# A change to a kernel

A Trainium2 kernel in raw Bass. Each change is traced through the code before it is run; then its result is given, and at the end why.

## The inputs

The reference program's inputs, by name, type and shape:

~~~text
x: float32 [1024, 512]
src: int32 [16384]
dst: int32 [16384]
L0_gnn_W: float32 [512, 512]
L0_gnn_b: float32 [512]
L0_ffn_router_w: float32 [512, 8]
L0_ffn_router_b: float32 [8]
L0_ffn_w1: float32 [8, 512, 1024]
L0_ffn_b1: float32 [8, 1024]
L0_ffn_wg: float32 [8, 1024, 1024]
L0_ffn_bg: float32 [8, 1024]
L0_ffn_wv: float32 [8, 1024, 1024]
L0_ffn_bv: float32 [8, 1024]
L0_ffn_w2: float32 [8, 1024, 512]
L0_ffn_b2: float32 [8, 512]
L1_gnn_wc: float32 [512, 512]
L1_gnn_wn: float32 [512, 512]
L1_gnn_bias: float32 [512]
L1_ffn_Wr: float32 [512, 8]
L1_ffn_br: float32 [8]
L1_ffn_W1: float32 [8, 512, 256]
L1_ffn_W2: float32 [8, 512, 256]
L1_ffn_W3: float32 [8, 256, 512]
~~~

## The kernel

This version passes the check below. Parts that the changes do not touch are left out, as marked.

~~~python
import concourse.bass as bass
from concourse import mybir
from contextlib import ExitStack
def gnn_moe_two_layer_kernel(
    nc, x, src, dst, gnn0_w, gnn0_b, router0_w, router0_b, w1, b1, wg, bg, wv, bv, w2, b2,
    wc, wn, gnn1_b, router1_w, router1_b, e1_w1, e1_w2, e1_w3, out,
):
    f32, bf16, f16, i32 = mybir.dt.float32, mybir.dt.bfloat16, mybir.dt.float16, mybir.dt.int32
    ALU = mybir.AluOpType
    ACT = mybir.ActivationFunctionType
    AX = mybir.AxisListType.X
    ds = bass.ds
    P = 128
    T, D = x.shape
    NT = T // P
    DK = D // P
    EDGES = src.shape[0]
    CG = 4
    NG = EDGES // (CG * P)
    E, _, H = w1.shape
    HK = H // P
    HALF = 512
    H1 = e1_w1.shape[2]
    HK1 = H1 // P
    SLOTS0 = 2 * T // P + E
    SLOTS1 = T // P + E
    NOH = 2
# ... lines 28 to 33 stand in the diff
            return ctx.enter_context(nc.sbuf_tensor(name, shape, dt))
        def sem(name):
            return ctx.enter_context(nc.semaphore(name))
# ... lines 37 to 51 stand in the diff
            for m in shape:
                n *= m
            words = n if dt in (f32, i32) else n // 2
            v = R[:, at:at + words]
            if dt != f32:
                v = v.bitcast(dt)
            if len(shape) == 2:
                v = v.rearrange("p (a b) -> p a b", a=shape[0])
# ... lines 60 to 73 stand in the diff
        ca_stage = region(2048, 2, T, dt=f16)
        cb_stage = split_flat[:, 0:2 * T].rearrange("p (a s) -> p a s", a=2)
# ... lines 76 to 78 left out
        b1_rows = region(3840, P)[0:E * HK]
        zero_b = region(4352, HALF, dt=bf16)
        edges_i = region(0, 2, CG * P, dt=i32)[0:NG]
        edges_f = region(1024, 2, CG * P)[0:NG]
        W_raw = region(4608, DK, D)
# ... lines 84 to 90 stand in the diff
        upper_b = sb("upper_b", [P, P], bf16)
        ones_f = sb("ones_f", [P, 1])
        eps_t = sb("eps_t", [P, 1])
# ... lines 94 to 99 left out
        before = sb("before", [P, E, E])
        last_tok = sb("last_tok", [P, NT])
        b1T = sb("b1T", [P, E * HK])
# ... lines 103 to 108 stand in the diff
        slot_row = sb("slot_row", [P, SLOTS1 + 1])
        slot_cmp = region(8192, SLOTS1 + 1, E)
        sm = sb("sm", [P, 8, NT])
# ... lines 112 to 119 left out
        rw1_sb = sb("rw1_sb", [P, DK, E])
# ... lines 121 to 127 left out
        nexp = sb("nexp", [P, 3, E])
        dest = sb("dest", [P, 2, NT])
        dest_i = sb("dest_i", [P, 2, NT], i32)
        PS = ctx.enter_context(nc.psum_tensor("PS", [P, 8, HALF], f32))
        dve_own, act_own, pool_own, pe_own = sem("dve_own"), sem("act_own"), sem("pool_own"), sem("pe_own")
        own_count = {}
        def after(eng, own, ins):
# ... lines 135 to 147 stand in the diff
        counts_copied, at_ready = sem("counts_copied"), sem("at_ready")
        cb_made = sem("cb_made")
        counts_out = [sem(f"counts_out{i}") for i in range(2)]
        edge_rows, edge_T_ps, edge_T_sb, span, span_ps, span_cols, span_row, etab_ready = (
            sem(n) for n in "edge_rows edge_T_ps edge_T_sb span span_ps span_cols span_row etab_ready".split())
        wt_ps, wt_sb = sem("wt_ps"), sem("wt_sb")
        with nc.Block() as block:
            @block.sync
# ... lines 156 to 165 stand in the diff
                    sp.dma_start(rb[:, :], rb_dram.rearrange("(a e) -> a e", a=1).broadcast_to([P, E])).then_inc(r_in, 16)
                sp.wait_ge(consts_ready, 1)
                zeros = zero_b.bitcast(f32).rearrange("p (a d) -> p a d", a=1)
                for slots, n in ((slots0_x, SLOTS0), (slots1_x, SLOTS1)):
                    sp.dma_start(slots.rearrange("(p s) d -> p (s d)", p=P).rearrange("p (m c) -> p m c", c=D // 2),
                                 zeros.broadcast_to([P, 2 * n, D // 2])).then_inc(zeros_out, 16)
                for t in range(NT):
                    sp.wait_ge(counts_copied, t + 1)
                    sp.dma_start(counts_d[0, t], ca_stage[:, t % 2, :]).then_inc(counts_out[t % 2], 16)
# ... lines 175 to 183 stand in the diff
            @block.gpsimd
            def _(pool):
                def own(ins):
                    after(pool, pool_own, ins)
                own(nc.gpsimd.memset(ident[:, :], 0.0))
                own(nc.gpsimd.affine_select(out=ident[:, :], in_=ident[:, :], compare_op=ALU.not_equal, fill=1.0,
                                            base=0, pattern=[[-1, P]], channel_multiplier=1))
# ... lines 191 to 230 left out
                def own(ins):
                    after(dve, dve_own, ins)
# ... lines 233 to 320 left out
        def norm_stats(own, act_ready, act_done, wait_tile=None):
# ... lines 322 to 332 left out
        with nc.Block() as block:
            @block.tensor
            def _(pe):
                for i in range(NT):
                    for c in range(NT):
# ... lines 338 to 350 stand in the diff
                    for c in range(NT):
# ... lines 352 to 376 left out
            def _(dve):
                def own(ins):
                    after(dve, dve_own, ins)
# ... lines 380 to 390 left out
                for i in range(NT + 1):
                    if i < NT:
                        nc.vector.tensor_scalar(XN[:, i, :], X[:, i, :], mv[:, i, 0:1], rstd[:, i:i + 1],
                                                ALU.subtract, ALU.mult).then_inc(xn_ready, 1)
                    if i >= 1:
                        dve.wait_ge(xa_ready, i)
                        nc.vector.tensor_tensor(XB[:, i - 1, :], XN[:, i - 1, :], XA[:, i - 1, :],
                                                ALU.subtract).then_inc(xs_ready, 1)
# ... lines 399 to 405 stand in the diff
                                                       PS[:, 4 + i % 2, :], ALU.mult, ALU.add))
                    nc.vector.scalar_tensor_tensor(X[:, i, :], PS[:, 4 + i % 2, :], dinv[:, i:i + 1], X[:, i, :],
                                                   ALU.mult, ALU.add).then_inc(out_done, 1)
            @block.scalar
            def _(act):
                act.wait_ge(stats0, 1)
                nc.scalar.activation(sm[:, 1, :], mv[:, :, 1], ACT.Sqrt, bias=eps_t[:, 0:1]).then_inc(std0, 1)
                act.wait_ge(deg_sb, 1)
                nc.scalar.activation(sm[:, 2, :], sm[:, 0, :], ACT.Sqrt).then_inc(std0, 1)
                for dk in range(DK):
# ... lines 416 to 422 stand in the diff
                for g in range(2 * DK):
                    dk, rh = g // 2, g % 2
                    act.wait_ge(mt_ps, g + 1)
                    nc.scalar.activation(MT[:, dk, rh * HALF:(rh + 1) * HALF], PS[:, 2 + g % 2, :], ACT.Copy,
                                         scale=1.0 / SPLIT).then_inc(mt_sb, 1)
# ... lines 428 to 453 left out
        def transposes_and_logits(pe, r, xnt, r_sb):
            for i in range(NT + 1):
                if i < NT:
                    pe.wait_ge(r.normed, i + 1)
                    if i >= 2:
                        pe.wait_ge(r.xnt_sb, i - 1)
                    for k in range(DK):
                        last = nc.tensor.transpose(PS[:, i % 2, k * P:(k + 1) * P], XN[:, i, k * P:(k + 1) * P],
                                                   ident[:, :])
                    last.then_inc(r.xnt_ps, 1)
                if i >= 1 and r_sb is not None:
                    pe.wait_ge(r.xnt_sb, i)
                    for k in range(DK):
                        last = nc.tensor.matmul(PS[:, 4, (i - 1) * E:i * E], xnt[:, i - 1, k, :], r_sb[:, k, :],
                                                start=(k == 0), stop=(k == DK - 1))
            if r_sb is not None:
                last.then_inc(r.logits_ps, 1)
        def xnt_copies(act, r, xnt):
            for i in range(NT):
                act.wait_ge(r.xnt_ps, i + 1)
                nc.scalar.activation(xnt[:, i, :, :], PS[:, i % 2, :].rearrange("p (k t) -> p k t", k=DK),
                                     ACT.Copy).then_inc(r.xnt_sb, 1)
# ... lines 476 to 513 left out
        def scatter(pool, r, slots, choices):
            pool.wait_ge(r.dest_ready, 1)
            for k in range(choices):
                for i in range(NT):
# ... lines 518 to 544 stand in the diff
                    after(dve, dve_own, ins)
                norm_tiles(own, r0)
                norm_apply(own, dve, r0)
                dve.wait_ge(r_in, 64)
# ... lines 549 to 556 left out
                own(nc.vector.tensor_tensor(rt[:, 0], rt[:, 2], spread(sm[:, 3, :], P, NT, E), ALU.mult))
                top_two(own)
# ... lines 559 to 570 stand in the diff
                transposes_and_logits(pe, r0, XNT, rw_sb)
                positions(pe, r0)
# ... lines 573 to 615 stand in the diff
                pool.dma_start(x_slot, slots0_x[0:P, :]).then_inc(xg_in, 16)
                with pool.Fori(1, total + 1) as s:
                    pool.wait_ge(xtr_ps, s)
                    pool.dma_start(x_slot, slots0_x[ds(s * P, P), :]).then_inc(xg_in, 16)
            @block.tensor
            def _(pe):
                def x_transposes():
# ... lines 623 to 632 stand in the diff
                        at = half * HALF + k * P
                        last = nc.tensor.transpose(PS[:, half, k * P:(k + 1) * P], gated[:, at:at + P], ident[:, :])
                    last.then_inc(gtr_ps, 1)
                pe.wait_ge(xg_in, 16)
# ... lines 637 to 749 stand in the diff
        zeros_ready = sem("zeros_ready")
        cb_ready, cb_ps, parts_ready, ut_part = (sem(n) for n in "cb_ready cb_ps parts_ready ut_part".split())
# ... lines 752 to 754 left out
        with nc.Block() as block:
# ... lines 756 to 769 left out
            def _(dve):
                def own(ins):
                    after(dve, dve_own, ins)
                dve.wait_ge(counts_in, 16)
                nc.vector.tensor_reduce(sm[:, 0, 0:1], CAB[:, NT:2 * NT, :].rearrange("p t s -> p (t s)"), AX, ALU.max,
                                        apply_absolute_value=True).then_inc(cb_ready, 1)
# ... lines 776 to 781 stand in the diff
                                                       ALU.mult, ALU.add))
                    own(nc.vector.scalar_tensor_tensor(X[:, i, :], picked[:, i, 1, :], gate[:, 1, i:i + 1], X[:, i, :],
# ... lines 784 to 844 left out
            def _(act):
# ... lines 846 to 850 left out
                for g in range(2 * DK):
                    dk, rh = g // 2, g % 2
                    act.wait_ge(ut_ps, g + 1)
                    nc.scalar.activation(MT[:, dk, rh * HALF:(rh + 1) * HALF], PS[:, 2 + g % 2, :], ACT.Copy,
                                         scale=1.0 / SPLIT).then_inc(ut_sb, 1)
# ... lines 856 to 858 left out
        with nc.Block() as block:
            r1 = route[1]
# ... lines 861 to 869 stand in the diff
                    after(dve, dve_own, ins)
                norm_tiles(own, r1)
                norm_apply(own, dve, r1)
                dve.wait_ge(r1.logits_ps, 1)
# ... lines 874 to 906 left out
                own(nc.vector.tensor_scalar(expert_of[0:1, :], slot_row[0:1, :], -1.0, None, ALU.add))
            @block.scalar
            def _(act):
                norm_std(act, r1)
                xnt_copies(act, r1, XNT)
                act.wait_ge(r1.exp_in, 1)
                nc.scalar.activation(sm[:, 7, :], sm[:, 6, :], ACT.Exp).then_inc(r1.exp_out, 1)
            @block.tensor
            def _(pe):
                transposes_and_logits(pe, r1, XNT, rw1_sb)
                pe.wait_ge(r1.pairs_ready, 1)
                for i in range(NT):
                    nc.tensor.matmul(PS[:, 5, 0:E], ones_b[:, :], oh_b[:, i, :], start=(i == 0), stop=(i == NT - 1))
                for m, hot in enumerate((oh_b, oh2_b)):
# ... lines 921 to 931 left out
        left = region(5632, H1)
# ... lines 933 to 939 left out
        with nc.Block() as block:
# ... lines 941 to 949 left out
            def _(pool):
                total = pool.value_load(rtab1[0:1, 2 * E:2 * E + 1], min_val=E, max_val=SLOTS1 - 1)
# ... lines 952 to 956 left out
            def _(pe):
# ... lines 958 to 961 left out
                def up(e, s):
                    for k in range(DK):
# ... lines 964 to 971 stand in the diff
                up(0, 0)
                total = pe.value_load(rtab1[0:1, 2 * E:2 * E + 1], min_val=E, max_val=SLOTS1 - 1)
# ... lines 974 to 994 left out
                def xT_copy():
                    nc.vector.tensor_copy(x1T, PS[:, 7, :].rearrange("p (k t) -> p k t", k=DK)).then_inc(x1T_ready, 1)
# ... lines 997 to 1033 left out
                def own(ins):
                    after(dve, dve_own, ins)
# ... lines 1036 to 1069 left out
~~~

## The check

Each version is built for the chip and then run in the instruction-level simulator with its race detector on. The run must end, and the outputs must be finite and agree with the reference within bounds. A version can fail by a data race, a semaphore race, a deadlock, NaN or inf, wrong values, a read of memory that it has not written, or a refusal by the build. The simulator fills memory that was never written with NaN and refuses most reads of bytes that still belong to an earlier tile.

## Change 1, to the kernel above

~~~diff
--- before.py
+++ after.py
@@ -28,6 +28,12 @@
     EPS = 1e-5
     BIG = 1e30
     SPLIT = 2048.0
+    W_UP, H_UP, G_UP = 512.0, 4.0, 1.0 / 16
+    PIECE = 1024
+    W1P, WGP, WVP, W2P = DK * H // PIECE, HK * H // PIECE, HK * H // PIECE, HK * D // PIECE
+    UPP, DOWNP = W1P + WGP, WVP + W2P
+    EP = UPP + DOWNP
+    RING = 4
     ctx = ExitStack()
     with ctx:
         def sb(name, shape, dt=f32):
@@ -37,15 +43,13 @@
         def dram(name, shape, dt=f32):
             return nc.dram_tensor(name, shape, dt, kind="Internal").ap()
         counts_d = dram("edge_counts", [2, NT, P, T], f16)
+        x_saved = dram("x_saved", [T, D])
         slots0_x = dram("slots0_x", [SLOTS0 * P, D])
         slots0_y = dram("slots0_y", [SLOTS0 * P, D])
         slots1_x = dram("slots1_x", [SLOTS1 * P, D])
         slots1_y = dram("slots1_y", [SLOTS1 * P, D])
         X = sb("X", [P, NT, D])
-        w1_sb = sb("w1_sb", [P, 2, DK, H])
-        wg_sb = sb("wg_sb", [P, 2, HK, H])
-        wv_sb = sb("wv_sb", [P, HK, H])
-        w2_sb = sb("w2_sb", [P, HK, D])
+        U = sb("U", [P, 2 * UPP + DOWNP, PIECE])
         R = sb("R", [P, 9216])
         def region(at, *shape, dt=f32):
             n = 1
@@ -60,14 +64,19 @@
             if len(shape) == 3:
                 v = v.rearrange("p (a b c) -> p a b c", a=shape[0], b=shape[1])
             return v
-        half_flat = wg_sb[:, :, :, :].rearrange("p q k h -> p (q k h)").bitcast(f16)
+        U_flat = U[:, :, :].rearrange("p b c -> p (b c)")
+        UH = U[:, :, :].bitcast(f16).rearrange("p b (a c) -> p b a c", a=2)
+        UP0, DOWN, UP1 = 0, UPP, UPP + DOWNP
+        ring = X[:, :, :].rearrange("p i d -> p (i d)").rearrange("p (r c) -> p r c", r=RING)
+        raw0 = U[:, UP1:UP1 + UPP, :]
+        half_flat = U_flat[:, 0:UPP * PIECE].bitcast(f16)
         CAB = half_flat[:, 0:2 * NT * T].rearrange("p (m s) -> p m s", s=T)
-        wv_flat = wv_sb[:, :, :].rearrange("p k h -> p (k h)")
+        wv_flat = U_flat[:, DOWN * PIECE:(DOWN + WVP) * PIECE]
         AT = wv_flat[:, 0:NT * T // 2].bitcast(f16).rearrange("p (t s) -> p t s", t=NT)
         split_flat = wv_flat[:, NT * T // 2:NT * T // 2 + NT * D].bitcast(f16)
         XA = split_flat[:, 0:NT * D].rearrange("p (i d) -> p i d", i=NT)
         XB = split_flat[:, NT * D:2 * NT * D].rearrange("p (i d) -> p i d", i=NT)
-        w2_flat = w2_sb[:, :, :].rearrange("p a b -> p (a b)")
+        w2_flat = U_flat[:, (DOWN + WVP) * PIECE:(DOWN + DOWNP) * PIECE]
         MT = w2_flat.rearrange("p (k t) -> p k t", k=DK)
         XNT = w2_flat.rearrange("p (i k t) -> p i k t", i=NT, k=DK)
         ct_stage = region(0, 2, T)
@@ -84,7 +93,6 @@
         WT = region(6656, DK, D)
         bias_bc = region(8704, D)
         XN = region(0, NT, D)
-        zero_row = X[:, 0, :]
         ident = sb("ident", [P, P])
         iota_h = sb("iota_h", [P, T], f16)
         ones_b = sb("ones_b", [P, P], bf16)
@@ -103,6 +111,7 @@
         etab = sb("etab", [1, 2 * NT], i32)
         parts = sb("parts", [1, 1], i32)
         rtab = sb("rtab", [1, 2 * E + 1], i32)
+        split_at = sb("split_at", [1, 3 * E], i32)
         rtab1 = sb("rtab1", [1, 2 * E + 1], i32)
         expert_of = sb("expert_of", [1, SLOTS1 + 1], i32)
         slot_idx = sb("slot_idx", [P, SLOTS1 + 1, E])
@@ -135,13 +144,13 @@
             own_count[id(own)] = own_count.get(id(own), 0) + 1
             ins.then_inc(own, 1)
             eng.wait_ge(own, own_count[id(own)])
-        edges_in, x_in, gw_in, gb_in, b1_in, r_in, zeros_out = (
-            sem(n) for n in "edges_in x_in gw_in gb_in b1_in r_in zeros_out".split())
-        w1_in = [sem(f"w1_in{i}") for i in range(2)]
-        wg_in = [sem(f"wg_in{i}") for i in range(2)]
-        wv_in, w2_in = sem("wv_in"), sem("w2_in")
-        bg_in = [sem(f"bg_in{i}") for i in range(2)]
-        bvb2_in = [sem("bv_in"), sem("b2_in")]
+        edges_in, x_in, gnn0_in, r_in, zeros_out = (
+            sem(n) for n in "edges_in x_in gnn0_in r_in zeros_out".split())
+        w1g_in = sem("w1g_in")
+        ring_in = [sem(f"ring_in{i}") for i in range(RING)]
+        hi_done, lo_done = sem("hi_done"), sem("lo_done")
+        bias_in = sem("bias_in")
+        x_moved = sem("x_moved")
         consts_ready = sem("consts_ready")
         oh_free = [sem(f"oh_free{t}") for t in range(NT)]
         oh_ready = [sem(f"oh_ready{t}") for t in range(NT)]
@@ -156,10 +165,10 @@
             def _(sp):
                 sp.dma_start(edges_i[:, 0, :], src.rearrange("(k e) -> k e", e=CG * P)).then_inc(edges_in, 16)
                 sp.dma_start(edges_i[:, 1, :], dst.rearrange("(k e) -> k e", e=CG * P)).then_inc(edges_in, 16)
-                sp.dma_start(W_raw, gnn0_w.rearrange("(o p) d -> p o d", p=P)).then_inc(gw_in, 16)
-                sp.dma_start(b1_rows[:, :], b1.rearrange("e (j p) -> (e j) p", p=P)).then_inc(b1_in, 16)
+                sp.dma_start(W_raw, gnn0_w.rearrange("(o p) d -> p o d", p=P)).then_inc(gnn0_in, 16)
+                sp.dma_start(b1_rows[:, :], b1.rearrange("e (j p) -> (e j) p", p=P)).then_inc(gnn0_in, 16)
                 sp.dma_start(X[:, :, :], x.rearrange("(i p) d -> p i d", p=P)).then_inc(x_in, 16)
-                sp.dma_start(bias_bc, gnn0_b.rearrange("(a d) -> a d", a=1).broadcast_to([P, D])).then_inc(gb_in, 16)
+                sp.dma_start(bias_bc, gnn0_b.rearrange("(a d) -> a d", a=1).broadcast_to([P, D])).then_inc(gnn0_in, 16)
                 for r_sb, rb, r_dram, rb_dram in ((rw_sb, rb_bc, router0_w, router0_b),
                                                   (rw1_sb, rb1_bc, router1_w, router1_b)):
                     sp.dma_start(r_sb[:, :, :], r_dram.rearrange("(k p) e -> p k e", p=P)).then_inc(r_in, 16)
@@ -175,9 +184,8 @@
                     sp.wait_ge(cb_made, t + 1)
                     sp.dma_start(counts_d[1, t], cb_stage[:, t % 2, :]).then_inc(counts_out[t % 2], 16)
                     if t == 0:
-                        for e in range(2):
-                            sp.dma_start(w1_sb[:, e], w1[e].rearrange("(k p) h -> p k h", p=P)).then_inc(w1_in[e], 16)
-                            sp.dma_start(wg_sb[:, e], wg[e].rearrange("(k p) h -> p k h", p=P)).then_inc(wg_in[e], 16)
+                        sp.dma_start(raw0[:, 0:W1P, :], w1[0].rearrange("(k p) h -> p k h", p=P)).then_inc(w1g_in, 16)
+                        sp.dma_start(raw0[:, W1P:UPP, :], wg[0].rearrange("(k p) h -> p k h", p=P)).then_inc(w1g_in, 16)
                 for i in range(2):
                     sp.wait_ge(counts_out[i], 32 * (NT // 2))
                 sp.wait_ge(zeros_out, 32)
@@ -338,13 +346,13 @@
                         last = nc.tensor.matmul(PS[:, 0, i:i + 1], AT[:, c, i * P:(i + 1) * P], ones_b[:, 0:1],
                                                 start=(c == 0), stop=(c == NT - 1))
                 last.then_inc(deg_ps, 1)
-                pe.wait_ge(gw_in, 16)
+                pe.wait_ge(gnn0_in, 48)
                 for dk in range(DK):
                     for o in range(DK):
                         last = nc.tensor.transpose(PS[:, 4 + dk, o * P:(o + 1) * P],
                                                    W_raw[:, o, dk * P:(dk + 1) * P], ident[:, :])
                     last.then_inc(wt_ps, 1)
-                pe.wait_ge(b1_in, 16)
+                pe.wait_ge(gnn0_in, 48)
                 nc.tensor.transpose(PS[:, 2, 0:E * HK], b1_rows[:, :], ident[0:E * HK, 0:E * HK]).then_inc(wt_ps, 1)
                 pe.wait_ge(dinv_ready, 1)
                 for i in range(NT):
@@ -399,7 +407,7 @@
                 dve.wait_ge(wdeg_ps, 1)
                 own(nc.vector.tensor_reduce(wdeg[:, :], PS[:, 1, 0:2 * NT].rearrange("p (i a) -> p i a", a=2), AX, ALU.add))
                 own(nc.vector.tensor_scalar(wdeg[:, :], wdeg[:, :], 1.0 / SPLIT, None, ALU.mult))
-                dve.wait_ge(gb_in, 16)
+                dve.wait_ge(gnn0_in, 48)
                 for i in range(NT):
                     dve.wait_ge(out_ps, i + 1)
                     own(nc.vector.scalar_tensor_tensor(PS[:, 4 + i % 2, :], bias_bc, wdeg[:, i:i + 1],
@@ -416,7 +424,7 @@
                     act.wait_ge(wt_ps, dk + 1)
                     nc.scalar.activation(WT[:, dk, :], PS[:, 4 + dk, :], ACT.Copy).then_inc(wt_sb, 1)
                 act.wait_ge(wt_ps, DK + 1)
-                nc.scalar.activation(b1T[:, :], PS[:, 2, 0:E * HK], ACT.Copy).then_inc(wt_sb, 1)
+                nc.scalar.activation(b1T[:, :], PS[:, 2, 0:E * HK], ACT.Copy, scale=H_UP).then_inc(wt_sb, 1)
                 for i in range(NT):
                     act.wait_ge(xn_ready, i + 1)
                     nc.scalar.activation(XA[:, i, :], XN[:, i, :], ACT.Copy).then_inc(xa_ready, 1)
@@ -518,27 +526,48 @@
                     nc.gpsimd.indirect_dma_start(slots, bass.IndirectOffsetOnAxis(dest_i[:, k, i:i + 1], 0),
                                                  XN[:, i, :], None).then_inc(r.scattered, 16)
             pool.wait_ge(r.scattered, 16 * NT * choices)
-        hT = region(0, HK, P)
+        hT = region(0, 2, HK, P, dt=f16)
         gated = region(1024, H)
+        h_whole = region(1024, HK, P)
         v_biased = region(2048, HALF)
-        gT = region(2560, HK, P)
-        bg_bc = region(4096, 2, H)
-        bv_bc = region(6144, H)
-        b2_bc = region(7168, D)
+        gT = region(2560, 2, HK, P, dt=f16)
+        bg_bc = region(4096, H)
+        bv_bc = region(5120, H)
+        b2_bc = region(6144, D)
         x_slot = region(7680, D)
-        xT = region(8192, DK, P)
+        xT = region(8192, 2, DK, P, dt=f16)
         y_slot = region(8704, D)
+        def load_piece(eng, e, i):
+            if i < WVP:
+                w, rows, first = wv, P, i
+            elif i < DOWNP:
+                w, rows, first = w2, 2 * P, i - WVP
+            elif i < DOWNP + W1P:
+                w, rows, first, e = w1, P, i - DOWNP, e + 1
+            else:
+                w, rows, first, e = wg, P, i - DOWNP - W1P, e + 1
+            part = w[ds(e, 1), first * rows:(first + 1) * rows, :].rearrange("a (k p) c -> p (a k) c", p=P)
+            to = ring[:, i % RING, :].rearrange("p (k c) -> p k c", k=rows // P)
+            eng.dma_start(to, part).then_inc(ring_in[i % RING], 16)
+        def split_high(piece, block):
+            nc.scalar.activation(UH[:, block, 0, :], piece, ACT.Copy, scale=W_UP).then_inc(hi_done, 1)
+        def split_low(piece, block):
+            nc.vector.scalar_tensor_tensor(UH[:, block, 1, :], piece, W_UP, UH[:, block, 0, :], ALU.mult,
+                                           ALU.subtract).then_inc(lo_done, 1)
         def row_bc(ap, n):
             return ap.rearrange("(a d) -> a d", a=1).broadcast_to([P, n])
         with nc.Block() as block:
             r0 = route[0]
             @block.sync
             def _(sp):
-                sp.dma_start(wv_sb[:, :, :], wv[0].rearrange("(k p) h -> p k h", p=P)).then_inc(wv_in, 16)
-                for e in range(2):
-                    sp.dma_start(bg_bc[:, e, :], row_bc(bg[e], H)).then_inc(bg_in[e], 16)
-                sp.dma_start(bv_bc, row_bc(bv[0], H)).then_inc(bvb2_in[0], 16)
-                sp.dma_start(b2_bc, row_bc(b2[0], D)).then_inc(bvb2_in[1], 16)
+                sp.dma_start(x_saved.rearrange("(i p) d -> p i d", p=P), X[:, :, :]).then_inc(x_moved, 16)
+                sp.dma_start(bg_bc, row_bc(bg[0], H)).then_inc(bias_in, 16)
+                sp.dma_start(bv_bc, row_bc(bv[0], H)).then_inc(bias_in, 16)
+                sp.dma_start(b2_bc, row_bc(b2[0], D)).then_inc(bias_in, 16)
+                sp.wait_ge(x_moved, 16)
+                sp.wait_ge(r0.normed, NT)
+                for i in range(RING):
+                    load_piece(sp, 0, i)
             @block.vector
             def _(dve):
                 def own(ins):
@@ -559,12 +588,24 @@
                 nc.vector.tensor_copy(gate[:, :, :], topv[:, :, :])
                 nc.vector.tensor_tensor(oh_b[:, :, :], rt[:, 1], rt[:, 2], ALU.add).then_inc(r0.mask_ready, 1)
                 slot_tables(own, dve, r0, rtab, [rt[:, 1], rt[:, 2]])
+                for g in range(3):
+                    nc.vector.tensor_scalar(split_at[0:1, g * E:g * E + E - 1], nexp[0:1, 0, 0:E - 1], -1.0, g + 1.0,
+                                            ALU.add, ALU.min)
+                    last = nc.vector.tensor_scalar(split_at[0:1, g * E + E - 1:g * E + E], nexp[0:1, 0, E - 1:E], 0.0,
+                                                   float(SLOTS0), ALU.mult, ALU.add)
+                own(last)
+                for i in range(UPP):
+                    dve.wait_ge(hi_done, i + 1)
+                    split_low(raw0[:, i, :], UP0 + i)
             @block.scalar
             def _(act):
                 norm_std(act, r0)
                 xnt_copies(act, r0, XNT)
                 act.wait_ge(r0.exp_in, 1)
                 nc.scalar.activation(rt[:, 2], rt[:, 1], ACT.Exp).then_inc(r0.exp_out, 1)
+                act.wait_ge(w1g_in, 32)
+                for i in range(UPP):
+                    split_high(raw0[:, i, :], UP0 + i)
             @block.tensor
             def _(pe):
                 pe.wait_ge(r_in, 64)
@@ -573,43 +614,56 @@
             @block.gpsimd
             def _(pool):
                 scatter(pool, r0, slots0_x, 2)
-        (h_ps, xtr_ps, xT_ready, hT_ready, g_ps, v_ps, g_biased, silu_done, v_ready, gated_ready, gtr_ps, gT_ready,
-         y_ps, y_free, y_sb, y_stored, xg_in) = (
-            sem(n) for n in "h_ps xtr_ps xT_ready hT_ready g_ps v_ps g_biased silu_done v_ready gated_ready gtr_ps "
-                            "gT_ready y_ps y_free y_sb y_stored xg_in".split())
+        (h_ps, xtr_ps, xT_high, xT_ready, h_biased, hT_high, hT_ready, g_ps, v_ps, g_biased, silu_done, v_ready,
+         gated_ready, gtr_ps, gT_high, gT_ready, y_ps, y_free, y_sb, y_stored, xg_in) = (
+            sem(n) for n in "h_ps xtr_ps xT_high xT_ready h_biased hT_high hT_ready g_ps v_ps g_biased silu_done "
+                            "v_ready gated_ready gtr_ps gT_high gT_ready y_ps y_free y_sb y_stored xg_in".split())
         all_stored, counts_in = sem("all_stored"), sem("counts_in")
         y_filled = [sem(f"y_filled{i}") for i in range(2)]
         def slots_of(eng, tab, e):
             n = eng.value_load(tab[0:1, ds(e, 1)], min_val=1, max_val=NT)
             base = eng.value_load(tab[0:1, ds(E + e, 1)], min_val=0, max_val=SLOTS0 - 2)
             return n, base
+        def split_times(eng, e):
+            return [eng.value_load(split_at[0:1, ds(g * E + e, 1)], min_val=0, max_val=SLOTS0) for g in range(3)]
+        AHEAD = [range(DOWNP, DOWNP + W1P), range(DOWNP + W1P, DOWNP + W1P + WGP // 2),
+                 range(DOWNP + W1P + WGP // 2, EP)]
+        def block_of(q, i):
+            return DOWN + i if i < DOWNP else (UP1, UP0)[q] + i - DOWNP
         with nc.Block() as block:
             @block.sync
             def _(sp):
+                def later_pieces(e, pieces):
+                    for i in pieces:
+                        sp.wait_ge(lo_done, e * EP + (UPP + i - RING + 1))
+                        load_piece(sp, e, i)
                 sp.wait_ge(xg_in, 16)
-                sp.dma_start(w2_sb[:, :, :], w2[0].rearrange("(k p) d -> p k d", p=P)).then_inc(w2_in, 16)
+                later_pieces(0, range(RING, EP))
                 total = sp.value_load(rtab[0:1, 2 * E:2 * E + 1], min_val=E, max_val=SLOTS0 - 1)
                 with sp.Fori(0, total) as s:
                     sp.sem_inc(y_filled[0], 16)
                 with sp.Fori(total, SLOTS0) as s:
                     sp.dma_start(slots0_y[ds(s * P, P), :], slots0_x[ds(s * P, P), :]).then_inc(y_filled[0], 16)
                 sp.wait_ge(y_filled[0], SLOTS0 * 16)
-                for e in range(1, E):
-                    done = sp.value_load(rtab[0:1, E + e:E + e + 1], min_val=1, max_val=SLOTS0 - 2)
-                    sp.wait_ge(v_ps, done * 2)
-                    sp.dma_start(wv_sb[:, :, :], wv[e].rearrange("(k p) h -> p k h", p=P)).then_inc(wv_in, 16)
+                def down_weights(e, done):
+                    later_pieces(e, range(RING))
+                    sp.wait_ge(g_biased, done * 2)
+                    sp.dma_start(bg_bc, bg[ds(e, 1), :].broadcast_to([P, H])).then_inc(bias_in, 16)
                     sp.wait_ge(v_ready, done * 2)
-                    sp.dma_start(bv_bc, row_bc(bv[e], H)).then_inc(bvb2_in[0], 16)
-                    sp.wait_ge(y_ps, done)
-                    sp.dma_start(w2_sb[:, :, :], w2[e].rearrange("(k p) d -> p k d", p=P)).then_inc(w2_in, 16)
+                    sp.dma_start(bv_bc, bv[ds(e, 1), :].broadcast_to([P, H])).then_inc(bias_in, 16)
                     sp.wait_ge(y_sb, done)
-                    sp.dma_start(b2_bc, row_bc(b2[e], D)).then_inc(bvb2_in[1], 16)
-                    if e + 1 < E:
-                        q = (e + 1) % 2
-                        sp.dma_start(w1_sb[:, q], w1[e + 1].rearrange("(k p) h -> p k h", p=P)).then_inc(w1_in[q], 16)
-                        sp.dma_start(wg_sb[:, q], wg[e + 1].rearrange("(k p) h -> p k h", p=P)).then_inc(wg_in[q], 16)
-                        sp.dma_start(bg_bc[:, q, :], row_bc(bg[e + 1], H)).then_inc(bg_in[q], 16)
+                    sp.dma_start(b2_bc, b2[ds(e, 1), :].broadcast_to([P, D])).then_inc(bias_in, 16)
+                    later_pieces(e, range(RING, DOWNP))
+                with sp.Fori(1, E - 1) as e:
+                    done = sp.value_load(rtab[0:1, ds(E + e, 1)], min_val=1, max_val=SLOTS0 - 2)
+                    down_weights(e, done)
+                    later_pieces(e, range(DOWNP, EP))
+                done = sp.value_load(rtab[0:1, 2 * E - 1:2 * E], min_val=1, max_val=SLOTS0 - 2)
+                down_weights(E - 1, done)
+                sp.wait_ge(v_ps, done * 2)
                 sp.dma_start(CAB, counts_d.rearrange("m t p s -> p (m t) s")).then_inc(counts_in, 16)
+                sp.wait_ge(lo_done, UPP + EP * (E - 1) + DOWNP)
+                sp.dma_start(X[:, :, :], x_saved.rearrange("(i p) d -> p i d", p=P)).then_inc(x_moved, 16)
             @block.gpsimd
             def _(pool):
                 total = pool.value_load(rtab[0:1, 2 * E:2 * E + 1], min_val=E, max_val=SLOTS0 - 1)
@@ -623,10 +677,16 @@
                     for k in range(DK):
                         last = nc.tensor.transpose(PS[:, 7, k * P:(k + 1) * P], x_slot[:, k * P:(k + 1) * P], ident[:, :])
                     last.then_inc(xtr_ps, 1)
-                def gate_or_value(w, half, bank, done):
-                    for k in range(HK):
-                        last = nc.tensor.matmul(PS[:, bank, :], hT[:, k, :], w[:, k, half * HALF:(half + 1) * HALF],
-                                                start=(k == 0), stop=(k == HK - 1))
+                def product(out, pairs, start, stop):
+                    for n, (left, right) in enumerate(pairs):
+                        for a, b in ((0, 0), (0, 1), (1, 0)):
+                            last = nc.tensor.matmul(out, left(a), right(b), start=(start and n == 0 and a + b == 0),
+                                                    stop=(stop and n == len(pairs) - 1 and a == 1))
+                    return last
+                def gate_or_value(first, half, bank, done):
+                    last = product(PS[:, bank, :], [
+                        (lambda a, k=k: hT[:, a, k, :],
+                         lambda b, k=k: UH[:, first + k, b, half * HALF:(half + 1) * HALF]) for k in range(HK)], True, True)
                     last.then_inc(done, 1)
                 def gated_transposes(half):
                     for k in range(4):
@@ -637,113 +697,176 @@
                 x_transposes()
                 with pe.Fori(0, E // 2) as pair:
                     for q in range(2):
-                        n, base = slots_of(pe, rtab, pair * 2 + q)
+                        e = pair * 2 + q
+                        n, base = slots_of(pe, rtab, e)
+                        first = (UP0, UP1)[q]
                         with pe.Fori(0, n) as j:
                             s = base + j
-                            pe.wait_ge(w1_in[q], pair * 16 + 16)
+                            pe.wait_ge(lo_done, e * EP + W1P)
                             pe.wait_ge(xT_ready, s + 1)
                             for m in range(HK):
-                                for k in range(DK):
-                                    last = nc.tensor.matmul(PS[:, m // 4, (m % 4) * P:(m % 4 + 1) * P],
-                                                            w1_sb[:, q, k, m * P:(m + 1) * P], xT[:, k, :],
-                                                            start=(k == 0), stop=(k == DK - 1))
+                                last = product(PS[:, m // 4, (m % 4) * P:(m % 4 + 1) * P], [
+                                    (lambda a, k=k: UH[:, first + k, a, m * P:(m + 1) * P],
+                                     lambda b, k=k: xT[:, b, k, :]) for k in range(DK)], True, True)
                                 if m % 4 == 3:
                                     last.then_inc(h_ps, 1)
                             pe.wait_ge(xg_in, s * 16 + 32)
                             x_transposes()
                             pe.wait_ge(hT_ready, s * 2 + 2)
-                            pe.wait_ge(wg_in[q], pair * 16 + 16)
-                            gate_or_value(wg_sb[:, q], 0, 2, g_ps)
-                            pe.wait_ge(wv_in, pair * 32 + 16 * q + 16)
-                            gate_or_value(wv_sb, 0, 4, v_ps)
-                            gate_or_value(wg_sb[:, q], 1, 3, g_ps)
+                            pe.wait_ge(lo_done, e * EP + UPP)
+                            gate_or_value(first + W1P, 0, 2, g_ps)
+                            gate_or_value(first + W1P, 1, 3, g_ps)
+                            pe.wait_ge(lo_done, e * EP + UPP + WVP)
+                            gate_or_value(DOWN, 0, 4, v_ps)
+                            gate_or_value(DOWN, 1, 5, v_ps)
+                            pe.wait_ge(lo_done, e * EP + EP)
                             pe.wait_ge(gated_ready, s * 2 + 1)
                             gated_transposes(0)
-                            gate_or_value(wv_sb, 1, 5, v_ps)
-                            pe.wait_ge(w2_in, pair * 32 + 16 * q + 16)
                             pe.wait_ge(y_free, s + 1)
                             for half in range(2):
                                 if half == 1:
                                     pe.wait_ge(gated_ready, s * 2 + 2)
                                     gated_transposes(1)
                                 pe.wait_ge(gT_ready, s * 2 + 1 + half)
-                                for k in range(4 * half, 4 * half + 4):
-                                    last = nc.tensor.matmul(PS[:, 6, :], gT[:, k, :], w2_sb[:, k, :],
-                                                            start=(k == 0), stop=(k == HK - 1))
+                                last = product(PS[:, 6, :], [
+                                    (lambda a, k=k: gT[:, a, k, :],
+                                     lambda b, k=k: UH[:, DOWN + WVP + k // 2, b, k % 2 * D:(k % 2 + 1) * D])
+                                    for k in range(4 * half, 4 * half + 4)], half == 0, half == 1)
                             last.then_inc(y_ps, 1)
+            def pieces_split(eng, split, q, e, pieces):
+                for i in pieces:
+                    if split is split_high:
+                        eng.wait_ge(ring_in[i % RING], e * (EP // RING * 16) + 16 * (i // RING + 1))
+                    else:
+                        eng.wait_ge(hi_done, e * EP + UPP + i + 1)
+                    split(ring[:, i % RING, :], block_of(q, i))
             @block.vector
             def _(dve):
+                def low_of_x(s):
+                    dve.wait_ge(xT_high, s + 1)
+                    nc.vector.scalar_tensor_tensor(xT[:, 1, :, :], PS[:, 7, :].rearrange("p (k t) -> p k t", k=DK), SPLIT,
+                                                   xT[:, 0, :, :], ALU.mult, ALU.subtract).then_inc(xT_ready, 1)
                 dve.sem_inc(y_free, 1)
+                low_of_x(0)
                 with dve.Fori(0, E // 2) as pair:
                     for q in range(2):
                         e = pair * 2 + q
                         n, base = slots_of(dve, rtab, e)
+                        times = split_times(dve, e)
+                        def split_ahead(g):
+                            with dve.If(j == times[g]):
+                                pieces_split(dve, split_low, q, e, AHEAD[g])
                         with dve.Fori(0, n) as j:
                             s = base + j
                             for half in range(2):
                                 dve.wait_ge(h_ps, s * 2 + 1 + half)
                                 bias = b1T[:, ds(e * HK + half * 4, 4)].rearrange("p (k a) -> p k a", a=1)
-                                nc.vector.tensor_tensor(hT[:, 4 * half:4 * half + 4, :],
-                                                        PS[:, half, :].rearrange("p (k t) -> p k t", k=4),
-                                                        bias.broadcast_to([P, 4, P]), ALU.add).then_inc(hT_ready, 1)
-                            dve.wait_ge(bg_in[q], pair * 16 + 16)
-                            dve.wait_ge(bvb2_in[0], pair * 32 + 16 * q + 16)
+                                nc.vector.scalar_tensor_tensor(h_whole[:, 4 * half:4 * half + 4, :],
+                                                               PS[:, half, :].rearrange("p (k t) -> p k t", k=4),
+                                                               H_UP / (W_UP * SPLIT), bias.broadcast_to([P, 4, P]),
+                                                               ALU.mult, ALU.add).then_inc(h_biased, 1)
+                            for half in range(2):
+                                k = slice(4 * half, 4 * half + 4)
+                                dve.wait_ge(hT_high, s * 2 + 1 + half)
+                                nc.vector.tensor_tensor(hT[:, 1, k, :], h_whole[:, k, :], hT[:, 0, k, :],
+                                                        ALU.subtract).then_inc(hT_ready, 1)
+                            low_of_x(s + 1)
+                            with dve.If(j < 1):
+                                pieces_split(dve, split_low, q, e, range(WVP))
+                            dve.wait_ge(bias_in, e * 48 + 48)
                             for half in range(2):
                                 cols = slice(half * HALF, (half + 1) * HALF)
                                 dve.wait_ge(g_ps, s * 2 + 1 + half)
-                                nc.vector.tensor_tensor(gated[:, cols], PS[:, 2 + half, :], bg_bc[:, q, cols],
-                                                        ALU.add).then_inc(g_biased, 1)
+                                nc.vector.scalar_tensor_tensor(gated[:, cols], PS[:, 2 + half, :], 1.0 / (W_UP * H_UP),
+                                                               bg_bc[:, cols], ALU.mult, ALU.add).then_inc(g_biased, 1)
+                            with dve.If(j < 1):
+                                pieces_split(dve, split_low, q, e, range(WVP, DOWNP))
+                            split_ahead(0)
+                            for half in range(2):
+                                cols = slice(half * HALF, (half + 1) * HALF)
                                 dve.wait_ge(v_ps, s * 2 + 1 + half)
-                                nc.vector.tensor_tensor(v_biased, PS[:, 4 + half, :], bv_bc[:, cols],
-                                                        ALU.add).then_inc(v_ready, 1)
+                                nc.vector.scalar_tensor_tensor(v_biased, PS[:, 4 + half, :], 1.0 / (W_UP * H_UP),
+                                                               bv_bc[:, cols], ALU.mult, ALU.add).then_inc(v_ready, 1)
                                 dve.wait_ge(v_ready, s * 2 + 1 + half)
                                 dve.wait_ge(silu_done, s * 2 + 1 + half)
                                 nc.vector.tensor_tensor(gated[:, cols], gated[:, cols], v_biased,
                                                         ALU.mult).then_inc(gated_ready, 1)
-                            dve.wait_ge(bvb2_in[1], pair * 32 + 16 * q + 16)
+                                if half == 0:
+                                    split_ahead(1)
+                                    dve.wait_ge(gated_ready, s * 2 + 1)
+                            for half in range(2):
+                                dve.wait_ge(gT_high, s * 2 + 1 + half)
+                                k = slice(4 * half, 4 * half + 4)
+                                nc.vector.scalar_tensor_tensor(gT[:, 1, k, :],
+                                                               PS[:, half, :].rearrange("p (k t) -> p k t", k=4), G_UP,
+                                                               gT[:, 0, k, :], ALU.mult, ALU.subtract).then_inc(gT_ready, 1)
+                            split_ahead(2)
                             dve.wait_ge(y_ps, s + 1)
                             dve.wait_ge(y_stored, s * 16 + 16)
-                            nc.vector.tensor_tensor(y_slot, PS[:, 6, :], b2_bc, ALU.add).then_inc(y_sb, 1)
+                            nc.vector.scalar_tensor_tensor(y_slot, PS[:, 6, :], 1.0 / (W_UP * G_UP), b2_bc, ALU.mult,
+                                                           ALU.add).then_inc(y_sb, 1)
                             dve.wait_ge(y_sb, s + 1)
                             dve.sem_inc(y_free, 1)
             @block.scalar
             def _(act):
-                def xT_copy():
-                    nc.scalar.activation(xT, PS[:, 7, :].rearrange("p (k t) -> p k t", k=DK),
-                                         ACT.Copy).then_inc(xT_ready, 1)
+                def high_of_x():
+                    nc.scalar.activation(xT[:, 0, :, :], PS[:, 7, :].rearrange("p (k t) -> p k t", k=DK),
+                                         ACT.Copy, scale=SPLIT).then_inc(xT_high, 1)
+                nc.scalar.activation(sm[:, 7, 0:1], eps_t[:, 0:1], ACT.Silu)
                 act.sem_inc(y_stored, 16)
                 act.wait_ge(xtr_ps, 1)
-                xT_copy()
+                high_of_x()
+                with act.Fori(0, E // 2) as pair:
+                    for q in range(2):
+                        e = pair * 2 + q
+                        n, base = slots_of(act, rtab, e)
+                        times = split_times(act, e)
+                        def split_ahead(g):
+                            with act.If(j == times[g]):
+                                pieces_split(act, split_high, q, e, AHEAD[g])
+                        with act.Fori(0, n) as j:
+                            s = nc.s_assert_within(base + j, 0, SLOTS0 - 2,
+                                                   skip_runtime_bounds_check_because="the slots in use are fewer")
+                            for half in range(2):
+                                act.wait_ge(h_biased, s * 2 + 1 + half)
+                                k = slice(4 * half, 4 * half + 4)
+                                nc.scalar.activation(hT[:, 0, k, :], h_whole[:, k, :], ACT.Copy).then_inc(hT_high, 1)
+                            act.wait_ge(xtr_ps, s + 2)
+                            high_of_x()
+                            with act.If(j < 1):
+                                act.wait_ge(hT_ready, s * 2 + 2)
+                                pieces_split(act, split_high, q, e, range(WVP))
+                            for half in range(2):
+                                cols = slice(half * HALF, (half + 1) * HALF)
+                                act.wait_ge(g_biased, s * 2 + 1 + half)
+                                nc.scalar.activation(gated[:, cols], gated[:, cols], ACT.Silu).then_inc(silu_done, 1)
+                            with act.If(j < 1):
+                                pieces_split(act, split_high, q, e, range(WVP, DOWNP))
+                            split_ahead(0)
+                            split_ahead(1)
+                            for half in range(2):
+                                act.wait_ge(gtr_ps, s * 2 + 1 + half)
+                                k = slice(4 * half, 4 * half + 4)
+                                nc.scalar.activation(gT[:, 0, k, :], PS[:, half, :].rearrange("p (k t) -> p k t", k=4),
+                                                     ACT.Copy, scale=G_UP).then_inc(gT_high, 1)
+                            split_ahead(2)
+                            act.wait_ge(y_sb, s + 1)
+                            act.dma_start(slots0_y[ds(s * P, P), :], y_slot).then_inc(y_stored, 16)
                 total = act.value_load(rtab[0:1, 2 * E:2 * E + 1], min_val=E, max_val=SLOTS0 - 1)
-                with act.Fori(0, total) as s:
-                    act.wait_ge(xtr_ps, s + 2)
-                    act.wait_ge(h_ps, s * 2 + 2)
-                    xT_copy()
-                    for half in range(2):
-                        cols = slice(half * HALF, (half + 1) * HALF)
-                        act.wait_ge(g_biased, s * 2 + 1 + half)
-                        nc.scalar.activation(gated[:, cols], gated[:, cols], ACT.Silu).then_inc(silu_done, 1)
-                    for half in range(2):
-                        act.wait_ge(gtr_ps, s * 2 + 1 + half)
-                        nc.scalar.activation(gT[:, 4 * half:4 * half + 4, :],
-                                             PS[:, half, :].rearrange("p (k t) -> p k t", k=4),
-                                             ACT.Copy).then_inc(gT_ready, 1)
-                    act.wait_ge(y_sb, s + 1)
-                    act.dma_start(slots0_y[ds(s * P, P), :], y_slot).then_inc(y_stored, 16)
                 act.wait_ge(y_stored, total * 16 + 16)
                 act.sem_inc(all_stored, 1)
-        w1_flat = w1_sb[:, :, :, :].rearrange("p q k h -> p (q k h)")
+        w1_flat = U_flat[:, UP1 * PIECE:UP1 * PIECE + 2 * NT * D]
         picked = w1_flat.rearrange("p (i k d) -> p i k d", i=NT, k=2)
         XNT1 = w1_flat[:, 0:NT * D].rearrange("p (i k t) -> p i k t", i=NT, k=DK)
         XA1 = half_flat[:, 2 * NT * T:2 * NT * T + NT * D].rearrange("p (i d) -> p i d", i=NT)
         XB1 = half_flat[:, 2 * NT * T + NT * D:2 * NT * T + 2 * NT * D].rearrange("p (i d) -> p i d", i=NT)
-        W12 = wg_sb[:, :, :, :].rearrange("p q k h -> p (q k h)").rearrange("p (e k h) -> p e k h", e=E, k=DK)
-        W3 = wv_sb[:, :, :].rearrange("p k h -> p (k h)").rearrange("p (e k d) -> p e k d", e=E, k=HK1)
+        W12 = U_flat[:, 0:E * DK * 2 * H1].rearrange("p (e k h) -> p e k h", e=E, k=DK)
+        W3 = U_flat[:, E * DK * 2 * H1:E * (DK * 2 * H1 + HK1 * D)].rearrange("p (e k d) -> p e k d", e=E, k=HK1)
         wc_sb = region(4096, DK, D)
         wn_sb = region(6144, DK, D)
         bias1_bc = region(8192, D)
         picked_in = [sem(f"picked_in{i}") for i in range(NT)]
-        gnn1_in, w12_in, w3_in = (sem(n) for n in "gnn1_in w12_in w3_in".split())
+        gnn1_in, mix1_in = (sem(n) for n in "gnn1_in mix1_in".split())
         indeg_ps, ut_ps, ut_sb, out1_ps, out1_done = (
             sem(n) for n in "indeg_ps ut_ps ut_sb out1_ps out1_done".split())
         mid = Norm("mid")
@@ -776,6 +899,7 @@
                 dve.wait_ge(cb_ps, 1)
                 own(nc.vector.tensor_reduce(parts_f[0:1, 0:1], PS[0:1, 4, 0:P], AX, ALU.max))
                 nc.vector.tensor_scalar(parts[0:1, :], parts_f[0:1, 0:1], 0.0, 1.0, ALU.is_gt, ALU.add).then_inc(parts_ready, 1)
+                dve.wait_ge(x_moved, 32)
                 for i in range(NT):
                     dve.wait_ge(picked_in[i], 32)
                     own(nc.vector.scalar_tensor_tensor(X[:, i, :], picked[:, i, 0, :], gate[:, 0, i:i + 1], X[:, i, :],
@@ -861,9 +985,9 @@
             @block.sync
             def _(sp):
                 for e in range(E):
-                    sp.dma_start(W12[:, e, :, 0:H1], e1_w1[e].rearrange("(k p) h -> p k h", p=P)).then_inc(w12_in, 16)
-                    sp.dma_start(W12[:, e, :, H1:2 * H1], e1_w2[e].rearrange("(k p) h -> p k h", p=P)).then_inc(w12_in, 16)
-                    sp.dma_start(W3[:, e, :, :], e1_w3[e].rearrange("(k p) d -> p k d", p=P)).then_inc(w3_in, 16)
+                    sp.dma_start(W12[:, e, :, 0:H1], e1_w1[e].rearrange("(k p) h -> p k h", p=P)).then_inc(mix1_in, 16)
+                    sp.dma_start(W12[:, e, :, H1:2 * H1], e1_w2[e].rearrange("(k p) h -> p k h", p=P)).then_inc(mix1_in, 16)
+                    sp.dma_start(W3[:, e, :, :], e1_w3[e].rearrange("(k p) d -> p k d", p=P)).then_inc(mix1_in, 16)
             @block.vector
             def _(dve):
                 def own(ins):
@@ -964,8 +1088,7 @@
                         last = nc.tensor.matmul(PS[:, ds(s % 2 + 4, 1), :], x1T[:, k, :], W12[:, ds(e, 1), k, :],
                                                 start=(k == 0), stop=(k == DK - 1))
                     last.then_inc(ab_ps, 1)
-                pe.wait_ge(w12_in, 32 * E)
-                pe.wait_ge(w3_in, 16 * E)
+                pe.wait_ge(mix1_in, 48 * E)
                 pe.wait_ge(x1_in, 16)
                 x_transposes()
                 pe.wait_ge(x1T_ready, 1)
~~~

### Trace

1. The diff, in order.
 - Constants for scales and pieces; `RING = 4`.
 - DRAM `x_saved`; the four weight tensors become `U`.
 - Views `UH`, `ring` (over X), `raw0`, `half_flat`, `wv_flat`, `w2_flat` move into `U`; `zero_row` goes; `split_at` added.
 - Load semaphores merged: `gnn0_in`, `w1g_in`, `ring_in`, `bias_in`; new `hi_done`, `lo_done`, `x_moved`.
 - First blocks: w1[0]/wg[0] go to `raw0`; waits become 48; b1T scaled by `H_UP`.
 - Regions hT, gT, xT become f16 pairs; `h_whole` shares gated's words.
 - Route block: X saved, ring filled, `split_at` made, 12 pieces split.
 - Expert block: streamed pieces, f16 three-term products, splits under `If`, X restored.
 - Later views: `w1_flat`, `W12` and `W3` cut from `U`; `mix1_in` replaces `w12_in` and `w3_in`; wait on `x_moved` 32.

2. Sizes. PS[:, 7, :] of 512 columns split by DK gives DK = 4, D = 512. Two halves of four blocks in gT give HK = 8, H = 1024. MT and XNT both fill w2's 4096 words, so T = 1024, NT = 8. W1P = 4, WGP = 8, WVP = 8, W2P = 4; UPP = DOWNP = 12, EP = 24. `U` has 36 blocks of 1024 words = 36864, equal to the old 8192 + 16384 + 8192 + 4096. Space does not grow apart from `split_at`. UP0 = 0, DOWN = 12, UP1 = 24. The ring has 4 slots of 1024 words, exactly X's 4096.

3. Merged first loads: three DMAs on `gnn0_in` give 48, and every printed waiter asks for 48. Full increments mean landed data. `w1g_in` 32 covers both raw0 loads. Closed.

4. Can ring loads destroy X? SP waits `x_moved` 16 and `r0.normed` NT before `load_piece(sp, 0, i)`. The save has landed and normalisation of all eight tiles is done; scatter reads XN. The restore waits `lo_done` ≥ 12 + 24(E-1) + 12, the last low split. Each low split waited `hi_done`, so ScalarE's ring reads are covered too. DVE waits `x_moved` 32 before updating X. Closed.

5. Ring counts. For e = 0, i = 4 SP waits `lo_done` 13, when piece 0 is split. For e = 1, i = 0 it waits 24 + 9 = 33 = 12 + 21, piece 20 of e = 0. ScalarE waits `ring_in[0]` ≥ 96 + 16 = 112 there, the seventh load of slot 0. Only one load per slot is in flight. PE for e = 1 waits 28 = 12 + 16, w1 pieces 12 to 15 done. All agree.

6. Can the split order deadlock? With n = 1 all times are 0: ScalarE splits 12..15, then 16..19; the latter loads need DVE's low splits 12..15, done before its v waits. PE's v product needs only `lo_done` up to WVP, and transposes need w2's pieces, both earlier on DVE. Pieces 20..23 follow low 16..19. With n = 2 all times are 1; with n ≥ 4 they are 1, 2, 3. The last expert gets SLOTS0, never met, and SP loads no ahead pieces. `down_weights` waits for the previous expert's tiles and, for its later pieces, for low splits of earlier pieces. No cycle, given that `nexp[0:1, 0, :]` holds the tile counts; its writer is left out.

7. Scales: h bank holds 512·2048·h, scaled by 4/(512·2048), plus 4·b1. g and v divide by 512·4; y divides by 512/16. The products keep high-high, high-low, low-high. A normalised x of 512 entries is below 22.7, times 2048 about 46300, within f16. Closed.

8. Buffers in the expert block. `h_whole` is overwritten by gated only after DVE waited both `hT_high` values. The next tile's `h_whole` write follows `gT_high`, hence the transposes. Bank 7 is rewritten by PE after `xT_ready`, posted after both reads. DVE reads bank 0 or 1 for gT low only after `gT_high`; PE waits both `gT_ready` before the next h product. CAB lands in blocks 0..11 after `v_ps` done*2, when expert E-2, the last user of UP0, has finished its reads. Closed.

9. Later views of `U`. CAB takes 16384 f16 and XA1, XB1 8192 more: 24576 f16 = 12 blocks, exactly. picked takes words 24576 to 32767. Disjoint from AT (12..15) and MT (20..23).

10. W12 and W3. The old wg_sb of 16384 words was split as E × 4 × h; the product fills a 512-column bank, so h = 512 and E = 8, H1 = 256, HK1 = 2. The new `W12` is words 0 to 16383. `W3 = U_flat[:, E * DK * 2 * H1:E * (DK * 2 * H1 + HK1 * D)]` is words 16384 to 24575, blocks 16 to 23. Which other view sits there? `w2_flat = U_flat[:, (DOWN + WVP) * PIECE:(DOWN + DOWNP) * PIECE]` is words 20480 to 24575, and `XNT` is all of it.

11. Is XNT live when W3 is loaded? In the r1 block SP runs `for e in range(E)` and issues `sp.dma_start(W3[:, e, :, :], ...)` with no wait. In the same block ScalarE runs `xnt_copies(act, r1, XNT)` and PE runs `transposes_and_logits(pe, r1, XNT, rw1_sb)`. W3[e] is words 16384 + 1024e onwards: e = 4 is 20480..21503, the words of XNT tiles 0 and 1; e = 7 is 23552..24575, tiles 6 and 7. For e = 4 to 7 the DMA writes exactly what ScalarE writes and PE reads.

12. Does any semaphore order them? The DMAs post `mix1_in`, which PE waits in the following block (`48 * E`). ScalarE's copies wait `r1.xnt_ps`, PE waits `r1.xnt_sb`; neither involves the DMAs. Formerly W3 was wv_sb and XNT was w2_sb, separate tensors, so the missing wait was harmless. The Trainium skill's DMA page gives the completion semaphore as a kernel author's only ordering for a DMA; none is used here.

13. Forecast: the expert pipeline's counts hold, including the risky ring over X. The unordered overlap of W3's DMAs with the r1 XNT copies and logits reads exists on every schedule. Wrong logits or weights would be its consequence, but the race detector should report the unordered accesses first.

Verdict before the run: it fails with a data race (chance of passing: 5 in 100).

### Result

The version failed with a data race.

~~~text
RaceCondition: Single-core race (core 0)
WRITE(U) without proper synchronization with prior op WRITE(U) that updates mix1_in to 240, but this WRITE only waited on mix1_in >= 0. The prior op is SDMA packets on HWDGE queue of SP (qSPDynamicHW) engines 0,1,2,3,4,5,6,7,8,9,10,11,12,13,14,15 (#258 on engine 0).
Prior Instruction I-6564 :  SP DMACopy out=[dt.float32@U_set+20480:[[36864, 128], [512, 2], [1, 512]]] in=[dt.float32@in_L1_ffn_W3_dram_set+524288:[[512, 128], [65536, 2], [1, 512]]] queue=qSPDynamicHW mode=Copy oob_is_err=True cce_op=AluOpType.bypass single_packet=False ant_dge_precooked=True  update:S[mix1_in]+=16
Current Instruction I-6721 : ACT Activation wait:S[xnt_ps_1]>=1 out=[dt.float32@U_set+20480:[[36864, 128], [1, 512]]] in=[dt.float32@PS_set:[[4096, 128], [1, 512]], 0, 1, 0] func=ActivationFunctionType.Copy  update:S[xnt_sb_1]++1
~~~

## Trying a fix

Steps 10 to 12 found this fault. I-6564 is SP's `W3` load for e = 4: its word is 20480 and `mix1_in` reaches 3 · 5 · 16 = 240. I-6721 is ScalarE's copy of `XNT` tile 0 at U+20480; its own wait is only `xnt_ps_1` ≥ 1.

~~~diff
--- before.py
+++ after.py
@@ -988,4 +988,6 @@
                     sp.dma_start(W12[:, e, :, 0:H1], e1_w1[e].rearrange("(k p) h -> p k h", p=P)).then_inc(mix1_in, 16)
                     sp.dma_start(W12[:, e, :, H1:2 * H1], e1_w2[e].rearrange("(k p) h -> p k h", p=P)).then_inc(mix1_in, 16)
+                    if e == E // 2:
+                        sp.wait_ge(r1.logits_ps, 1)
                     sp.dma_start(W3[:, e, :, :], e1_w3[e].rearrange("(k p) d -> p k d", p=P)).then_inc(mix1_in, 16)
             @block.vector
~~~

PE posts `r1.logits_ps` on its last logits matmul, after waiting for every `r1.xnt_sb` copy, so SP's wait orders W3 for e = 4 to 7 after all copies and reads of `XNT`. W3 for e = 0 to 3 ends at word 20479. Nothing printed before that post waits on `mix1_in`, so no cycle forms, and `48 * E` still counts 24 loads. The risk is a left-out later user of w2's old words, or a second fault in the last blocks. Chance of passing: 77 in 100.

The patched version passed the check.

The pass bears out the race and its cure; no chip ran the patched version. SP's wait orders `W3` for e = 4 to 7 after the last logits matmul. It gives up the overlap of those loads, and of `W12` for e = 5 to 7 behind them, with the `XNT` work. Moving the r1 `XNT` to words 32768 to 36863 of `U`, in no printed later view, would need no wait, but left-out uses are unseen.

## Why change 1 failed

Two accesses to the same bytes, at least one of them a write, must be ordered one after the other; the race detector's message reports two writes without such an order. The Trainium skill's DMA page adds that DMA engines do not wait on semaphores, so the issuing sequencer has to wait before dispatch. In the passing kernel `W3` lay in `wv_sb` and `XNT` in `w2_sb`, so separate tensors protected them.

A chip could be harmed too (not run): a copy landing after the DMA destroys weights of experts 4 to 7, and a DMA landing between a copy and the logits matmuls that read it destroys their input.

The trace in hindsight. The trace's forecast was right, with the cause reached. Steps 10 to 12 decided it.

One step is false in a detail. Step 8 says "CAB lands in blocks 0..11"; `CAB` holds 2 * 8 * 1024 = 16384 f16, which is 8192 words, so blocks 0 to 7. Its ordering argument is unaffected.

The shapes inferred in steps 2 and 10 agree with the message's row of 36864 and its `[65536, 2], [1, 512]` pattern. Step 6 left the writer of `nexp` open; the patched version keeps those split counts and ran to the end in the simulator.

To carry over. When separate tensors are merged into one arena and later views are cut afresh, list each view's word range by phase and check that every DMA is ordered, by a wait or a barrier, against each other access to the words it touches, unless both only read.
